# A change to a kernel

A Trainium2 kernel in Tile for eight cores. Each change is traced through the code before it is run; then its result is given, and at the end why.

## The inputs

From the reference program:

~~~python
kernel_name = 'mk_decoder_preln_d1_seqx_r4_6ab490'
~~~

The reference program's inputs, by name, type and shape, before any split over the cores:

~~~text
x: bfloat16 [8, 256, 512]
ctx_2048: bfloat16 [8, 256, 512]
L0_attn_w_qkv: bfloat16 [1536, 512]
L0_attn_w_out: bfloat16 [512, 512]
L0_xattn_encoding: bfloat16 [2, 1, 1, 512, 16]
L0_xattn_Wq: bfloat16 [256, 256]
L0_xattn_bq: bfloat16 [256]
L0_xattn_Wk: bfloat16 [256, 256]
L0_xattn_bk: bfloat16 [256]
L0_xattn_Wv: bfloat16 [256, 256]
L0_xattn_bv: bfloat16 [256]
L0_xattn_Wm: bfloat16 [256, 256]
L0_xattn_bm: bfloat16 [256]
L0_ffn_Wg: bfloat16 [16, 512]
L0_ffn_W1: bfloat16 [16, 352, 512]
L0_ffn_W3: bfloat16 [16, 352, 512]
L0_ffn_W2: bfloat16 [16, 512, 352]
L0_ffn_Ws1: bfloat16 [704, 512]
L0_ffn_Ws3: bfloat16 [704, 512]
L0_ffn_Ws2: bfloat16 [512, 704]
~~~

## The kernel

This version passes the check below. Lines that stand in the diff are not repeated here, as marked.

~~~python
from concourse import mybir
BF = mybir.dt.bfloat16
F16 = mybir.dt.float16
F32 = mybir.dt.float32
AF = mybir.ActivationFunctionType
ALU = mybir.AluOpType
AX = mybir.AxisListType
G8 = [list(range(8))]
IT = [(0, 128), (128, 128), (256, 96)]
def input_shard_spec():
    D = ("core_a", "core_b", "hbm")
    return {
        "x": (D, None, None),
        "ctx_2048": (D, None, None),
        "L0_ffn_W1": (D, None, None),
        "L0_ffn_W3": (D, None, None),
        "L0_ffn_W2": (D, None, None),
    }
def kernel(tc, ins, outs):
    nc = tc.nc
    out = outs[0]
    V, S, P, T = nc.vector, nc.scalar, nc.gpsimd, nc.tensor
    mm = T.matmul
    keep = tc.sbuf_pool(name="keep", bufs=1)
    keep_p = keep.__enter__()
    def kt(shape, dt, name):
        return keep_p.tile(shape, dt, name=name)
    identb = kt([128, 128], BF, "identb")
    identh = kt([128, 128], F16, "identh")
    for idt in (identh, identb):
        P.memset(idt[:], 0.0)
        P.affine_select(out=idt[:], in_=idt[:], pattern=[[-1, 128]], base=0, channel_multiplier=1,
                        compare_op=ALU.not_equal, fill=1.0)
    mhalf = kt([128, 1], F32, "mhalf")
    P.memset(mhalf[:], -0.5)
    everyA = kt([128, 8, 4352], BF, "everyA")
    mine2 = keep_p.tile([128, 2, 4352], BF, name="mine2", tag="mine")
    mineA, mineB = mine2[:, 0], mine2[:, 1]
    ws13T = kt([128, 4, 1408], BF, "ws13T")
    ws2T = kt([128, 6, 512], BF, "ws2T")
    wgT = kt([128, 4, 16], BF, "wgT")
    x2 = kt([128, 2, 512], F32, "x2")
# ... lines 43 to 58 stand in the diff
            return ps.tile(shape, dt, name=name, tag="s", bufs=2)
        def pA(shape, dt, name):
            return ps.tile(shape, dt, name=name, tag="acc", bufs=2)
        stage = everyA[:].rearrange("p r f -> p (r f)")
        xs = at.tile([128, 2, 512], BF, name="xs")
        nc.sync.dma_start(out=xs[:], in_=ins["x"][0].rearrange("(t p) d -> p t d", p=128))
        wqkv_n = stage[:, 0:6144].rearrange("p (t d) -> p t d", d=512)
        wv_ = ins["L0_attn_w_qkv"].rearrange("(t p) d -> p t d", p=128)
        for c in (0, 2, 1, 3, 4, 5):
            nc.sync.dma_start(out=wqkv_n[:, 2 * c:2 * c + 2], in_=wv_[:, 2 * c:2 * c + 2])
        wx = {}
        for w in ("Wk", "Wv", "Wq", "Wm"):
            wx[w] = at.tile([128, 2, 256], BF, name="n" + w)
        ctx = at.tile([128, 2, 512], BF, name="ctx")
        def ldx(w):
            nc.sync.dma_start(out=wx[w][:], in_=ins["L0_xattn_" + w].rearrange("(t p) d -> p t d", p=128))
        ldx("Wk")
        nc.sync.dma_start(out=ctx[:], in_=ins["ctx_2048"][0].rearrange("(t p) d -> p t d", p=128))
        encN = at.tile([128, 4, 2, 16], BF, name="encN")
        for s in range(2):
            nc.sync.dma_start(out=encN[:, :, s], in_=ins["L0_xattn_encoding"][s, 0, 0].rearrange("(t p) d -> p t d", p=128))
        bt = at.tile([128, 2, 4], BF, name="bt")
        for i, b in enumerate(("bq", "bk", "bv", "bm")):
            if i != 2:
                nc.sync.dma_start(out=bt[:, :, i], in_=ins["L0_xattn_" + b].rearrange("(t p) -> p t", p=128))
        for w in ("Wq", "Wv", "Wm"):
            ldx(w)
        wo_n = stage[:, 6144:8192].rearrange("p (t d) -> p t d", d=512)
        nc.sync.dma_start(out=wo_n, in_=ins["L0_attn_w_out"].rearrange("(t p) d -> p t d", p=128))
        bvb = at.tile([128, 256], BF, name="bvb")
        nc.sync.dma_start(out=bvb[:], in_=ins["L0_xattn_bv"][None, :].broadcast_to([128, 256]))
        wg_n = at.tile([16, 512], BF, name="wg_n")
        nc.sync.dma_start(out=wg_n[:], in_=ins["L0_ffn_Wg"][:, :])
        xn_ = []
        off = 8192
        for e in range(2):
            t3 = []
            for w in ("L0_ffn_W1", "L0_ffn_W3"):
                n = stage[:, off:off + 1536].rearrange("p (t d) -> p t d", d=512)
                off += 1536
                nc.sync.dma_start(out=n[:, 0:2], in_=ins[w][e, 0:256].rearrange("(t p) d -> p t d", p=128))
                nc.sync.dma_start(out=n[0:96, 2], in_=ins[w][e, 256:352])
                t3.append(n)
            n = stage[:, off:off + 1408].rearrange("p (t d) -> p t d", d=352)
            off += 1408
            nc.sync.dma_start(out=n, in_=ins["L0_ffn_W2"][e].rearrange("(t p) d -> p t d", p=128))
            t3.append(n)
            xn_.append(t3)
        ws_n = []
        for w in range(2):
            for half in range(2):
                n = at.tile([128, 3, 512], BF, name="nws", bufs=4)
                src = ins["L0_ffn_Ws%d" % (1, 3)[w]][352 * half:352 * half + 352]
                nc.sync.dma_start(out=n[:, 0:2], in_=src[0:256].rearrange("(t p) d -> p t d", p=128))
                nc.sync.dma_start(out=n[0:96, 2], in_=src[256:352])
# ... lines 114 to 205 stand in the diff
                v0 = base[:, :, :, 0]
                v1 = base[:, :, :, 1].rearrange("p b j (e f) -> p b j e f", f=2)
                P.affine_select(out=v0, in_=v0, pattern=[[-1, 2], [-2, 4], [-16, 16]], base=128 * ot - 8 * a,
                                channel_multiplier=1, compare_op=ALU.not_equal, fill=1.0)
                for f, (bs, val) in enumerate(((-16, -1.0), (0, 1.0))):
# ... lines 211 to 216 stand in the diff
                            channel_multiplier=1, compare_op=ALU.not_equal, fill=1.0)
# ... lines 218 to 345 stand in the diff
                mm(pl[:], lhsT=zT[:, k, 128 * t:128 * t + 128], rhs=wgT[:, k], start=(k == 0), stop=(k == 3))
            nmx = at.tile([128, 1], F32, name="nmx", bufs=2)
            V.tensor_reduce(out=nmx[:], in_=pl[:], axis=AX.X, op=ALU.max, negate=True)
            ex = at.tile([128, 4, 4], F32, name="ex", bufs=2)
            sm = at.tile([128, 1], F32, name="sm", bufs=2)
            S.activation(out=ex[:].rearrange("p a b -> p (a b)"), in_=pl[:], func=AF.Exp, bias=nmx[:, 0:1], accum_out=sm[:])
            V.reciprocal(sm[:], sm[:])
            gm = at.tile([128, 8], F32, name="gm", bufs=2)
            V.memset(gm[:, 4:8], -1.0)
            V.tensor_reduce(out=gm[:, 0:4], in_=ex[:], axis=AX.X, op=ALU.max)
            g8 = at.tile([128, 8], F32, name="g8", bufs=2)
            V.max(out=g8[:], in_=gm[:])
            V.tensor_scalar(out=gm[:, 0:4], in0=gm[:, 0:4], scalar1=g8[:, 1:2], scalar2=None, op0=ALU.is_ge)
            V.tensor_tensor(out=ex[:], in0=ex[:], in1=gm[:, 0:4].unsqueeze(2).broadcast_to([128, 4, 4]), op=ALU.mult)
            exf = ex[:].rearrange("p a b -> p (a b)")
            V.max(out=g8[:], in_=exf)
# ... lines 362 to 400 stand in the diff
            (recv,) = cc.sems
            inc = cc.remote_dma_broadcast_einops(everyB[:], mineB, remote_sem=recv, repeat="R p f -> S p R f")
            cc.wait_inc(recv, inc, acquire=[everyB[:]])
        combT = mo.tile([16, 256], F16, name="combT")
        pcT = pmo.tile([16, 256], F16, name="pcT", tag="u", bufs=6)
        for t in range(2):
            T.transpose(pcT[:, 128 * t:128 * t + 128], comb[:, t], identh[:])
        V.tensor_copy(combT[:], pcT[:])
        sel = mo.tile([16, 16, 128], F16, name="sel")
        P.memset(sel[:], 0.0)
        P.affine_select(out=sel[:], in_=sel[:], pattern=[[-1, 16], [0, 128]], base=0, channel_multiplier=1,
                        compare_op=ALU.not_equal, fill=1.0)
        cb = mo.tile([128, 16, 256], BF, name="cb")
        for e in range(0, 16, 2):
            pcb = pmo.tile([128, 2, 256], F32, name="pcb", tag="u", bufs=6)
            for ee in range(2):
                mm(pcb[:, ee], lhsT=sel[:, e + ee], rhs=combT[:], start=True, stop=True)
            (eS if e % 4 else eV)(cb[:, e:e + 2], pcb[:])
        yps = [pmo.tile([128, 512], F32, name="y%d" % t) for t in range(2)]
        units = []
        for half in range(2):
            for it in range(3):
                units.append((ws13T, 704 * half, ws2T[:, 3 * half + it], None, it))
        for e in range(16):
            ev = (everyA, everyB)[e // 8]
            v13 = ev[:, e % 8, 0:2816].rearrange("p (k i) -> p k i", k=4)
            for it in range(3):
                units.append((v13, 0, ev[:, e % 8, 2816 + 512 * it:2816 + 512 * it + 512], e, it))
        def eid(e):
            return 2 * (e % 8) + e // 8
        pend = None
        nU = len(units)
        def second(i, h):
            w13, off, w2, e, it = units[i]
            r = IT[it][1]
            for t in range(2):
                mm(yps[t][:], lhsT=h[0:r, 128 * t:128 * t + 128], rhs=w2[0:r], start=(i == 0), stop=(i == nU - 1))
        hs = []
        for i, (w13, off, w2, e, it) in enumerate(units):
            i0, r = IT[it]
            pu = pmo.tile([128, 2, 256], F32, name="pu", tag="u", bufs=6)
            for w in range(2):
                for k in range(4):
                    mm(pu[0:r, w], lhsT=w13[:, k, off + 352 * w + i0:off + 352 * w + i0 + r], rhs=zT[:, k], start=(k == 0), stop=(k == 3))
            sg = mo.tile([128, 256], BF, name="sg", bufs=3)
            S.activation(out=sg[0:r], in_=pu[0:r, 0], func=AF.Silu)
            h = mo.tile([128, 256], BF, name="h", bufs=4)
            V.tensor_tensor(out=h[0:r], in0=pu[0:r, 1], in1=sg[0:r], op=ALU.mult)
            if e is not None:
                V.tensor_tensor(out=h[0:r], in0=h[0:r], in1=cb[0:r, eid(e)], op=ALU.mult)
            hs.append(h)
            if i >= 2:
                second(i - 2, hs[i - 2])
        second(nU - 2, hs[nU - 2])
        second(nU - 1, hs[nU - 1])
        om = mo.tile([128, 1024], BF, name="om")
        allo = keep_p.tile([128, 8, 1024], BF, name="allo", tag="mine")
        for t in range(2):
            V.tensor_tensor(out=om[:, 512 * t:512 * t + 512], in0=yps[t][:], in1=x2[:, t], op=ALU.add)
        with tc.collective(replica_groups=G8, shared_outs=[allo[:]], sems=1) as cc:
            (recv,) = cc.sems
            inc = cc.remote_dma_broadcast_einops(allo[:], om[:], remote_sem=recv, repeat="R p f -> S p R f")
            cc.wait_inc(recv, inc, acquire=[allo[:]])
        for q in range(4):
            (nc.sync if q % 2 == 0 else nc.scalar).dma_start(
                out=out[2 * q:2 * q + 2].rearrange("r (t p) d -> p r t d", p=128),
                in_=allo[:, 2 * q:2 * q + 2].rearrange("p r (t d) -> p r t d", t=2))
    keep.__exit__(None, None, None)
~~~

## The check

Each version is built for the chip and then run in the instruction-level simulator with its race detector on. The run must end, and the outputs must be finite and agree with the reference within bounds. A version can fail by a data race, a semaphore race, a deadlock, NaN or inf, wrong values, a read of memory that it has not written, or a refusal by the build. The simulator fills memory that was never written with NaN and refuses most reads of bytes that still belong to an earlier tile. Tile gives a tile its slot at its first write; tiles of one tag take their slots in the order in which the code first writes them, while other ready work may be reordered; a deadlock over slots is found when the kernel is built.

## Change 1, to the kernel above

~~~diff
--- before.py
+++ after.py
@@ -43,16 +43,28 @@
     zT = kt([128, 4, 256], F16, "zT")
     comb = kt([128, 2, 16], F16, "comb")
     eV, eS = V.tensor_copy, S.copy
-    def layernorm(src, dst, pool, tag):
-        st = pool.tile([128, 6], F32, name="st" + tag, tag="lnst", bufs=2)
-        mv = pool.tile([128, 2], F32, name="mv" + tag, tag="lnmv", bufs=2)
-        rs = pool.tile([128, 1], F32, name="rs" + tag, tag="lnrs", bufs=2)
-        V.bn_stats(out=st[:], in_=src)
-        V.bn_aggr(out=mv[:], in_=st[:])
-        P.tensor_scalar(out=rs[:], in0=mv[:, 1:2], scalar1=1e-5, scalar2=None, op0=ALU.add)
-        P.tensor_tensor(out=rs[:], in0=rs[:], in1=mhalf[:], op=ALU.pow)
+    ET_ = mybir.EngineType
+    order = tc.manual_schedule(engines={ET_.PE, ET_.DVE, ET_.Activation, ET_.Pool})
+    def ln_stats(src_parts, pool, tag):
+        n = len(src_parts)
+        st = pool.tile([128, n, 6], F32, name="st" + tag, tag="lnst", bufs=4)
+        mv = pool.tile([128, 2], F32, name="mv" + tag, tag="lnmv", bufs=4)
+        for q, sp in enumerate(src_parts):
+            V.bn_stats(out=st[:, q], in_=sp)
+        V.bn_aggr(out=mv[:], in_=st[:].rearrange("p n s -> p (n s)"))
+        return mv
+    def ln_rstd(mv, pool, tag, negmean=False):
+        rs = pool.tile([128, 2], F32, name="rs" + tag, tag="lnrs", bufs=4)
+        P.tensor_scalar(out=rs[:, 1:2], in0=mv[:, 1:2], scalar1=1e-5, scalar2=None, op0=ALU.add)
+        P.tensor_tensor(out=rs[:, 0:1], in0=rs[:, 1:2], in1=mhalf[:], op=ALU.pow)
+        if negmean:
+            P.tensor_scalar(out=rs[:, 1:2], in0=mv[:, 0:1], scalar1=rs[:, 0:1], scalar2=-1.0, op0=ALU.mult, op1=ALU.mult)
+        return rs
+    def ln_apply(dst, src, mv, rs):
         V.tensor_scalar(out=dst, in0=src, scalar1=mv[:, 0:1], scalar2=rs[:, 0:1], op0=ALU.subtract, op1=ALU.mult)
-    with tc.sbuf_pool(name="at", bufs=1) as at, tc.psum_pool(name="ps", bufs=1) as ps:
+    def ln_apply_act(dst, src, rs):
+        S.activation(out=dst, in_=src, func=AF.Identity, scale=rs[:, 0:1], bias=rs[:, 1:2])
+    with tc.sbuf_pool(name="at", bufs=1) as at, tc.psum_pool(name="ps", bufs=1) as ps, order:
         def pm(shape, dt, name):
             return ps.tile(shape, dt, name=name, tag="m", bufs=2)
         def pS(shape, dt, name):
@@ -114,92 +126,8 @@
                 ws_n.append(n)
         ws2_n = at.tile([128, 4, 704], BF, name="nws2")
         nc.sync.dma_start(out=ws2_n[:], in_=ins["L0_ffn_Ws2"].rearrange("(t p) d -> p t d", p=128))
-        xn1 = at.tile([128, 2, 512], F16, name="xn1", tag="xn")
-        xnT = at.tile([128, 4, 256], F16, name="xnT")
-        for t in range(2):
-            layernorm(xs[:, t], xn1[:, t], at, "1")
-            tp = pA([128, 4, 128], F16, "tp")
-            for k in range(4):
-                T.transpose(tp[:, k], xn1[:, t, 128 * k:128 * k + 128], identh[:])
-            eV(xnT[:, :, 128 * t:128 * t + 128], tp[:])
-        wqkvT = [at.tile([128, 4, 256], BF, name="wqkvT", tag="t2k", bufs=6) for _ in range(6)]
-        for n_, c in enumerate((0, 2, 1, 3, 4, 5)):
-            tw = pS([128, 4, 256], BF, "tw")
-            for rr in range(2):
-                for k in range(4):
-                    T.transpose(tw[:, k, 128 * rr:128 * rr + 128], wqkv_n[:, 2 * c + rr, 128 * k:128 * k + 128], identb[:])
-            (eS if n_ % 3 == 1 else eV)(wqkvT[c][:], tw[:])
-        qk = at.tile([128, 4, 2, 256], BF, name="qk")
-        for g in range(4):
-            pq = pA([128, 2, 256], F32, "pq")
-            for w in range(2):
-                for k in range(4):
-                    mm(pq[:, w], lhsT=wqkvT[2 * w + g // 2][:, k, 128 * (g % 2):128 * (g % 2) + 128], rhs=xnT[:, k],
-                       start=(k == 0), stop=(k == 3))
-            (eS if g % 2 else eV)(qk[:, g], pq[:])
-        vaug = at.tile([128, 2, 16, 33], BF, name="vaug")
-        P.memset(vaug[:, :, :, 32:33], 1.0)
-        for t in range(2):
-            pv = pA([128, 512], F32, "pv")
-            for c in range(2):
-                for k in range(4):
-                    mm(pv[:, 256 * c:256 * c + 256], lhsT=xnT[:, k, 128 * t:128 * t + 128], rhs=wqkvT[4 + c][:, k],
-                       start=(k == 0), stop=(k == 3))
-            (eS if t else eV)(vaug[:, t, :, 0:32], pv[:].rearrange("p (h d) -> p h d", d=32))
-        woT = at.tile([128, 4, 512], BF, name="woT", tag="t4k")
-        for r in range(0, 4, 2):
-            tw = pm([128, 4, 256], BF, "two")
-            for rr in range(2):
-                for k in range(4):
-                    T.transpose(tw[:, k, 128 * rr:128 * rr + 128], wo_n[:, r + rr, 128 * k:128 * k + 128], identb[:])
-            eV(woT[:, :, 128 * r:128 * r + 256], tw[:])
-        yn = at.tile([128, 2, 512], BF, name="yn", tag="yx")
-        for half in range(2):
-            py = [pA([128, 8, 33], F32, "py") for _ in range(2)]
-            for hp in range(4):
-                h0 = half * 8 + hp * 2
-                sps = pS([128, 2, 512], F32, "sps")
-                for jj in range(2):
-                    h = h0 + jj
-                    g, j = h // 4, h % 4
-                    sl = slice(32 * j, 32 * j + 32)
-                    mm(sps[:, jj, 0:256], lhsT=qk[sl, g, 1, 0:128], rhs=qk[sl, g, 0, 0:256], start=True, stop=True,
-                       tile_position=(32 * j, 0))
-                    mm(sps[:, jj, 256:384], lhsT=qk[sl, g, 1, 128:256], rhs=qk[sl, g, 0, 128:256], start=True, stop=True,
-                       tile_position=(32 * j, 0))
-                pt = at.tile([128, 2, 3, 128], BF, name="pt", bufs=3)
-                S.activation(out=pt[:].rearrange("p a b c -> p a (b c)"), in_=sps[:, :, 0:384], func=AF.Exp, scale=32 ** -0.5)
-                pd = pt[:, :, 0:3:2]
-                P.affine_select(out=pd, in_=pd, pattern=[[0, 2], [0, 2], [1, 128]], base=0,
-                                channel_multiplier=-1, compare_op=ALU.is_ge, fill=0.0)
-                for jj in range(2):
-                    h = h0 + jj
-                    hh = hp * 2 + jj
-                    mm(py[0][:, hh], lhsT=pt[:, jj, 0], rhs=vaug[:, 0, h], start=True, stop=True)
-                    mm(py[1][:, hh], lhsT=pt[:, jj, 1], rhs=vaug[:, 0, h], start=True, stop=False)
-                    mm(py[1][:, hh], lhsT=pt[:, jj, 2], rhs=vaug[:, 1, h], start=False, stop=True)
-            for t in range(2):
-                rec = at.tile([128, 8, 1], F32, name="rec", bufs=2)
-                V.reciprocal(rec[:], py[t][:, :, 32:33])
-                V.tensor_tensor(out=yn[:, t, 256 * half:256 * half + 256].rearrange("p (h d) -> p h d", d=32),
-                                in0=py[t][:, :, 0:32], in1=rec[:].broadcast_to([128, 8, 32]), op=ALU.mult)
-        yT = at.tile([128, 4, 256], BF, name="yT")
-        x1 = x2
-        xn2 = at.tile([128, 2, 512], F16, name="xn2", tag="xn")
-        for t in range(2):
-            tp = pA([128, 4, 128], BF, "tpy")
-            for k in range(4):
-                T.transpose(tp[:, k], yn[:, t, 128 * k:128 * k + 128], identb[:])
-            (eS if t else eV)(yT[:, :, 128 * t:128 * t + 128], tp[:])
-            po = pA([128, 512], F32, "po")
-            for k in range(4):
-                mm(po[:], lhsT=yT[:, k, 128 * t:128 * t + 128], rhs=woT[:, k], start=(k == 0), stop=(k == 3))
-            V.tensor_tensor(out=x1[:, t], in0=po[:], in1=xs[:, t], op=ALU.add)
-            layernorm(x1[:, t], xn2[:, t], at, "2")
         permQ = at.tile([128, 2, 4, 4, 2, 16], BF, name="permQ")
-        P.memset(permQ[:], 0.0)
-        dup = at.tile([128, 4, 2, 16], F16, name="dup")
-        ones2 = at.tile([128, 2, 32], BF, name="ones2")
+        V.memset(permQ[:], 0.0)
         for ot in range(2):
             for a in range(2):
                 base = permQ[:, ot, 2 * a:2 * a + 2]
@@ -211,6 +139,14 @@
                     vv = v1[:, :, :, :, f]
                     P.affine_select(out=vv, in_=vv, pattern=[[-1, 2], [-2, 4], [-32, 8]], base=128 * ot - 8 * a + bs,
                                     channel_multiplier=1, compare_op=ALU.not_equal, fill=val)
+        permQf = permQ[:].rearrange("p t g j s d -> p t (g j s d)")
+        xn1 = at.tile([128, 2, 512], F16, name="xn1", tag="xn")
+        xnT = at.tile([128, 4, 256], F16, name="xnT")
+        mvs = [ln_stats([xs[:, t]], at, "1") for t in range(2)]
+        rss = [ln_rstd(mvs[t], at, "1") for t in range(2)]
+        dup = at.tile([128, 4, 2, 16], F16, name="dup")
+        vaug = at.tile([128, 2, 16, 33], BF, name="vaug")
+        P.memset(vaug[:, :, :, 32:33], 1.0)
         P.tensor_copy(dup[:].rearrange("p j s d -> p (j s d)"), identh[:])
         for s in range(2):
             P.affine_select(out=dup[:, :, s], in_=dup[:, :, s], pattern=[[-32, 4], [-1, 16]], base=-16 * (1 - s),
@@ -218,128 +154,395 @@
         encA = at.tile([128, 4, 4, 32], BF, name="encA")
         for r in range(4):
             P.tensor_copy(encA[:, :, r], encN[:].rearrange("p t s d -> p t (s d)"))
+        ones2 = at.tile([128, 2, 32], BF, name="ones2")
         P.memset(ones2[:], 0.0)
         P.memset(ones2[:, 0, 0:16], 1.0)
         P.memset(ones2[:, 1, 16:32], 1.0)
-        wL = {}
-        pr = permQ[:].rearrange("p t g j s d -> p t (g j s d)")
-        for w in ("Wk", "Wq"):
-            wL[w] = at.tile([128, 2, 512], BF, name="L" + w)
-            for k in range(2):
+        vp = at.tile([128, 4, 16, 32], BF, name="vp")
+        P.memset(vp[:], 0.0)
+        wmA = at.tile([128, 2, 2, 8, 16], BF, name="wmA")
+        wbv = at.tile([128, 2, 256], F32, name="wbv")
+        from collections import deque
+        todo, late = deque(), deque()
+        def flush():
+            while late:
+                late.popleft()()
+        def bg(n=1):
+            for _ in range(n):
+                flush()
+                if todo:
+                    todo.popleft()()
+        wL = {w: at.tile([128, 2, 512], BF, name="L" + w) for w in ("Wk", "Wq")}
+        def permute_w(w, k, ev):
+            def f():
                 tw = pm([128, 512], F32, "twx")
                 for ot in range(2):
-                    mm(tw[:], lhsT=wx[w][:, ot, 128 * k:128 * k + 128], rhs=pr[:, ot], start=(ot == 0), stop=(ot == 1))
-                (eS if k else eV)(wL[w][:, k], tw[:])
-        pb = pm([128, 4, 2], F32, "pb")
-        for g in range(4):
-            for ot in range(2):
-                mm(pb[:, g], lhsT=permQ[:, ot, g].rearrange("p j s d -> p (j s d)"), rhs=bt[:, ot, 0:2], start=(ot == 0), stop=(ot == 1))
+                    mm(tw[:], lhsT=wx[w][:, ot, 128 * k:128 * k + 128], rhs=permQf[:, ot], start=(ot == 0), stop=(ot == 1))
+                late.append(lambda: ev(wL[w][:, k], tw[:]))
+            return f
         bcol = at.tile([128, 4, 2], F32, name="bcol")
-        eV(bcol[:], pb[:])
-        te = pm([128, 512], BF, "te")
-        for t in range(4):
-            T.transpose(te[:, 128 * t:128 * t + 128], encA[:, t].rearrange("p r d -> p (r d)"), identb[:])
         ET = at.tile([128, 512], BF, name="ET")
-        eV(ET[:], te[:])
+        def bias_rot():
+            pb = pm([128, 4, 2], F32, "pb")
+            for g in range(4):
+                for ot in range(2):
+                    mm(pb[:, g], lhsT=permQ[:, ot, g].rearrange("p j s d -> p (j s d)"), rhs=bt[:, ot, 0:2], start=(ot == 0), stop=(ot == 1))
+            te = pm([128, 512], BF, "te")
+            for t in range(4):
+                T.transpose(te[:, 128 * t:128 * t + 128], encA[:, t].rearrange("p r d -> p (r d)"), identb[:])
+            late.append(lambda: eV(bcol[:], pb[:]))
+            late.append(lambda: eV(ET[:], te[:]))
         kx = at.tile([128, 4, 512], F16, name="kx")
-        for g in range(4):
-            pk = pm([128, 512], F32, "pk")
+        t12 = {}
+        def kx1(g):
+            def f():
+                pk = pm([128, 512], F32, "pk")
+                t12[g] = at.tile([128, 512], F16, name="t12", bufs=2)
+                for k in range(2):
+                    mm(pk[:], lhsT=wL["Wk"][:, k, 128 * g:128 * g + 128], rhs=ctx[:, k], start=(k == 0), stop=(k == 1))
+                late.append(lambda: V.scalar_tensor_tensor(out=t12[g][:], in0=pk[:], scalar=bcol[:, g, 1:2], in1=ET[:], op0=ALU.add, op1=ALU.mult))
+            return f
+        def kx2(g, ev):
+            def f():
+                pk = pm([128, 512], F32, "pk2")
+                mm(pk[:], lhsT=dup[:].rearrange("p j s d -> p (j s d)"), rhs=t12[g][:], start=True, stop=True)
+                late.append(lambda: ev(kx[:, g], pk[:]))
+            return f
+        wvT = at.tile([128, 2, 256], BF, name="wvT")
+        def wv_t():
+            tw = pm([128, 2, 256], BF, "twv")
             for k in range(2):
-                mm(pk[:], lhsT=wL["Wk"][:, k, 128 * g:128 * g + 128], rhs=ctx[:, k], start=(k == 0), stop=(k == 1))
-            t12 = at.tile([128, 512], F16, name="t12", bufs=2)
-            V.scalar_tensor_tensor(out=t12[:], in0=pk[:], scalar=bcol[:, g, 1:2], in1=ET[:], op0=ALU.add, op1=ALU.mult)
-            pk2 = pm([128, 512], F32, "pk2")
-            mm(pk2[:], lhsT=dup[:].rearrange("p j s d -> p (j s d)"), rhs=t12[:], start=True, stop=True)
-            (eS if g % 2 else eV)(kx[:, g], pk2[:])
-        tw = pm([128, 2, 256], BF, "twv")
-        for k in range(2):
+                for o in range(2):
+                    T.transpose(tw[:, k, 128 * o:128 * o + 128], wx["Wv"][:, o, 128 * k:128 * k + 128], identb[:])
+            late.append(lambda: eV(wvT[:], tw[:]))
+        def v_proj(mt, evs):
+            def f():
+                pv = pm([128, 2, 256], F32, "pvx")
+                for m2 in range(2):
+                    for k in range(2):
+                        mm(pv[:, m2], lhsT=ctx[:, k, 128 * (mt + m2):128 * (mt + m2) + 128], rhs=wvT[:, k], start=(k == 0), stop=(k == 1))
+                def ev():
+                    for m2 in range(2):
+                        for b in range(2):
+                            evs[b](vp[:, mt + m2].rearrange("p (hh b) c -> p b hh c", b=2)[:, b, :, 16 * b:16 * b + 16],
+                                   pv[:, m2].rearrange("p (d hh b) -> p b hh d", d=16, b=2)[:, b])
+                late.append(ev)
+            return f
+        wmT = at.tile([128, 2, 256], BF, name="wmT")
+        def wm_pool():
             for o in range(2):
-                T.transpose(tw[:, k, 128 * o:128 * o + 128], wx["Wv"][:, o, 128 * k:128 * k + 128], identb[:])
-        wvT = at.tile([128, 2, 256], BF, name="wvT")
-        eV(wvT[:], tw[:])
-        vp = at.tile([128, 4, 16, 32], BF, name="vp")
-        P.memset(vp[:], 0.0)
-        for mt in range(0, 4, 2):
-            pv = pm([128, 2, 256], F32, "pvx")
-            for m2 in range(2):
+                for a in range(2):
+                    P.tensor_copy(wmA[:, o, a], wx["Wm"][:, o].rearrange("p (d a j) -> p a j d", d=16, a=2)[:, a])
+            for o in range(2):
+                P.tensor_tensor(out=wbv[:, o], in0=wx["Wm"][:, o], in1=bvb[:], op=ALU.mult)
+        def wm_t():
+            tw = pm([128, 2, 256], BF, "twm")
+            for a in range(2):
+                for o in range(2):
+                    T.transpose(tw[:, a, 128 * o:128 * o + 128], wmA[:, o, a].rearrange("p j d -> p (j d)"), identb[:])
+            late.append(lambda: eV(wmT[:], tw[:]))
+        woT = at.tile([128, 4, 512], BF, name="woT", tag="t4k")
+        def wo_t(r, ev):
+            def f():
+                tw = pm([128, 4, 256], BF, "two")
+                for rr in range(2):
+                    for k in range(4):
+                        T.transpose(tw[:, k, 128 * rr:128 * rr + 128], wo_n[:, r + rr, 128 * k:128 * k + 128], identb[:])
+                late.append(lambda: ev(woT[:, :, 128 * r:128 * r + 256], tw[:]))
+            return f
+        def wg_t():
+            tw = pm([128, 4, 16], BF, "twg")
+            for k in range(4):
+                T.transpose(tw[:, k], wg_n[:, 128 * k:128 * k + 128], identb[0:16, 0:16])
+            late.append(lambda: eV(wgT[:], tw[:]))
+        def e13(mine, nat, k):
+            def f():
+                tw = pm([128, 2, 352], BF, "tw1")
+                for w in range(2):
+                    for it, (i0, r) in enumerate(IT):
+                        T.transpose(tw[:, w, i0:i0 + r], nat[w][0:r, it, 128 * k:128 * k + 128], identb[0:r, 0:r])
+                late.append(lambda: eV(mine[:, 704 * k:704 * k + 704], tw[:].rearrange("p w i -> p (w i)")))
+            return f
+        def e2(mine, nat, it):
+            def f():
+                i0, r = IT[it]
+                tw = pm([128, 512], BF, "tw2")
+                for k in range(4):
+                    T.transpose(tw[0:r, 128 * k:128 * k + 128], nat[2][:, k, i0:i0 + r], identb[:])
+                late.append(lambda: eV(mine[0:r, 2816 + 512 * it:2816 + 512 * it + 512], tw[0:r]))
+            return f
+        def share_a():
+            with tc.collective(replica_groups=G8, shared_outs=[everyA[:]], sems=1) as cc:
+                (recv,) = cc.sems
+                inc = cc.remote_dma_broadcast_einops(everyA[:], mineA, remote_sem=recv, repeat="R p f -> S p R f")
+                cc.wait_inc(recv, inc, acquire=[everyA[:]])
+        def ws13(w, half, k):
+            def f():
+                n = ws_n[2 * w + half]
+                tw = pm([128, 2, 352], BF, "twsh")
+                for kk in range(2):
+                    for it, (i0, r) in enumerate(IT):
+                        T.transpose(tw[:, kk, i0:i0 + r], n[0:r, it, 128 * (k + kk):128 * (k + kk) + 128], identb[0:r, 0:r])
+                late.append(lambda: eV(ws13T[:, k:k + 2, 704 * half + 352 * w:704 * half + 352 * w + 352], tw[:]))
+            return f
+        def ws2(half, it):
+            def f():
+                i0, r = IT[it]
+                tw = pm([128, 512], BF, "tws2")
+                for k in range(4):
+                    T.transpose(tw[0:r, 128 * k:128 * k + 128], ws2_n[:, k, 352 * half + i0:352 * half + i0 + r], identb[:])
+                late.append(lambda: eV(ws2T[0:r, 3 * half + it], tw[0:r]))
+            return f
+        todo.extend([permute_w("Wk", 0, eV), permute_w("Wk", 1, eS), bias_rot, kx1(0), wv_t, kx2(0, eS), kx1(1),
+                     permute_w("Wq", 0, eV), kx2(1, eS), permute_w("Wq", 1, eS), wo_t(0, eV), v_proj(0, (eV, eS)), wo_t(2, eV), v_proj(2, (eV, eV)),
+                     kx1(2), kx1(3), kx2(2, eV), kx2(3, eS), wm_t, wg_t])
+        expA = [e13(mineA, xn_[0], k) for k in range(4)] + [e2(mineA, xn_[0], it) for it in range(3)]
+        expB = [e13(mineB, xn_[1], k) for k in range(4)] + [e2(mineB, xn_[1], it) for it in range(3)]
+        expS = [ws13(w, h, k) for w in range(2) for h in range(2) for k in (0, 2)] + [ws2(h, it) for h in range(2) for it in range(3)]
+        P.memset(mineA[96:128, 3840:4352], 0.0)
+        P.memset(mineB[96:128, 3840:4352], 0.0)
+        wqkvT = [at.tile([128, 4, 256], BF, name="wqkvT", tag="t2k", bufs=6) for _ in range(6)]
+        qk = at.tile([128, 4, 2, 256], BF, name="qk")
+        def TW(c, ev):
+            tw = pm([128, 4, 256], BF, "tw")
+            for rr in range(2):
+                for k in range(4):
+                    T.transpose(tw[:, k, 128 * rr:128 * rr + 128], wqkv_n[:, 2 * c + rr, 128 * k:128 * k + 128], identb[:])
+            ev(wqkvT[c][:], tw[:])
+        def QK(g, ev):
+            pq = pS([128, 2, 256], F32, "pq")
+            for w in range(2):
+                for k in range(4):
+                    mm(pq[:, w], lhsT=wqkvT[2 * w + g // 2][:, k, 128 * (g % 2):128 * (g % 2) + 128], rhs=xnT[:, k],
+                       start=(k == 0), stop=(k == 3))
+            ev(qk[:, g], pq[:])
+        def VP(c, ev):
+            pv = pm([128, 2, 256], F32, "pv")
+            for t in range(2):
+                for k in range(4):
+                    mm(pv[:, t], lhsT=xnT[:, k, 128 * t:128 * t + 128], rhs=wqkvT[4 + c][:, k], start=(k == 0), stop=(k == 3))
+            ev(vaug[:, :, 8 * c:8 * c + 8, 0:32], pv[:].rearrange("p t (h d) -> p t h d", d=32))
+        pts_ = {}
+        def SC(u):
+            sps = pS([128, 2, 512], F32, "sps")
+            for jj in range(2):
+                h = 2 * u + jj
+                g, j = h // 4, h % 4
+                sl = slice(32 * j, 32 * j + 32)
+                mm(sps[:, jj, 0:256], lhsT=qk[sl, g, 1, 0:128], rhs=qk[sl, g, 0, 0:256], start=True, stop=True, tile_position=(32 * j, 0))
+            for jj in range(2):
+                h = 2 * u + jj
+                g, j = h // 4, h % 4
+                sl = slice(32 * j, 32 * j + 32)
+                mm(sps[:, jj, 256:384], lhsT=qk[sl, g, 1, 128:256], rhs=qk[sl, g, 0, 128:256], start=True, stop=True,
+                   tile_position=(32 * j, 0))
+            pt = at.tile([128, 2, 3, 128], BF, name="pt", bufs=4)
+            S.activation(out=pt[:].rearrange("p a b c -> p a (b c)"), in_=sps[:, :, 0:384], func=AF.Exp, scale=32 ** -0.5)
+            pd = pt[:, :, 0:3:2]
+            P.affine_select(out=pd, in_=pd, pattern=[[0, 2], [0, 2], [1, 128]], base=0,
+                            channel_multiplier=-1, compare_op=ALU.is_ge, fill=0.0)
+            pts_[u] = pt
+        pys = {}
+        def AVs(u):
+            half, hp = u // 4, u % 4
+            if hp == 0:
+                pys[half] = [pA([128, 8, 33], F32, "py") for _ in range(2)]
+            py, pt = pys[half], pts_.pop(u)
+            for jj in range(2):
+                h, hh = 2 * u + jj, hp * 2 + jj
+                mm(py[0][:, hh], lhsT=pt[:, jj, 0], rhs=vaug[:, 0, h], start=True, stop=True)
+                mm(py[1][:, hh], lhsT=pt[:, jj, 1], rhs=vaug[:, 0, h], start=True, stop=False)
+                mm(py[1][:, hh], lhsT=pt[:, jj, 2], rhs=vaug[:, 1, h], start=False, stop=True)
+        yn = at.tile([128, 2, 512], BF, name="yn", tag="yx")
+        yT = at.tile([128, 4, 256], BF, name="yT")
+        def norm_y(half):
+            for t in range(2):
+                py = pys[half][t]
+                rec = at.tile([128, 8, 1], F32, name="rec", bufs=2)
+                V.reciprocal(rec[:], py[:, :, 32:33])
+                V.tensor_tensor(out=yn[:, t, 256 * half:256 * half + 256].rearrange("p (h d) -> p h d", d=32),
+                                in0=py[:, :, 0:32], in1=rec[:].broadcast_to([128, 8, 32]), op=ALU.mult)
+        def y_t(half, ev):
+            tp = pm([128, 2, 256], BF, "tpy")
+            for t in range(2):
                 for k in range(2):
-                    mm(pv[:, m2], lhsT=ctx[:, k, 128 * (mt + m2):128 * (mt + m2) + 128], rhs=wvT[:, k], start=(k == 0), stop=(k == 1))
-            for m2 in range(2):
-                for b in range(2):
-                    (eS if b else eV)(vp[:, mt + m2].rearrange("p (hh b) c -> p b hh c", b=2)[:, b, :, 16 * b:16 * b + 16],
-                                      pv[:, m2].rearrange("p (d hh b) -> p b hh d", d=16, b=2)[:, b])
-        wmA = at.tile([128, 2, 2, 8, 16], BF, name="wmA")
-        for o in range(2):
-            for a in range(2):
-                P.tensor_copy(wmA[:, o, a], wx["Wm"][:, o].rearrange("p (d a j) -> p a j d", d=16, a=2)[:, a])
-        tw = pm([128, 2, 256], BF, "twm")
-        for a in range(2):
-            for o in range(2):
-                T.transpose(tw[:, a, 128 * o:128 * o + 128], wmA[:, o, a].rearrange("p j d -> p (j d)"), identb[:])
-        wmT = at.tile([128, 2, 256], BF, name="wmT")
-        eV(wmT[:], tw[:])
-        wbv = at.tile([128, 2, 256], F32, name="wbv")
-        cst = at.tile([128, 2], F32, name="cst")
-        for o in range(2):
-            P.tensor_tensor(out=wbv[:, o], in0=wx["Wm"][:, o], in1=bvb[:], op=ALU.mult)
-        V.tensor_reduce(out=cst[:], in_=wbv[:], axis=AX.X, op=ALU.add)
-        V.tensor_tensor(out=cst[:], in0=cst[:], in1=bt[:, :, 3], op=ALU.add)
-        tw = pm([128, 4, 16], BF, "twg")
-        for k in range(4):
-            T.transpose(tw[:, k], wg_n[:, 128 * k:128 * k + 128], identb[0:16, 0:16])
-        eV(wgT[:], tw[:])
+                    T.transpose(tp[:, k, 128 * t:128 * t + 128], yn[:, t, 256 * half + 128 * k:256 * half + 128 * k + 128], identb[:])
+            ev(yT[:, 2 * half:2 * half + 2], tp[:])
+        TW(0, eV)
+        TW(2, eS)
+        for t in range(2):
+            ln_apply(xn1[:, t], xs[:, t], mvs[t], rss[t])
+        for t in range(2):
+            tp = pA([128, 4, 128], F16, "tp")
+            for k in range(4):
+                T.transpose(tp[:, k], xn1[:, t, 128 * k:128 * k + 128], identh[:])
+            (eS if t else eV)(xnT[:, :, 128 * t:128 * t + 128], tp[:])
+        TW(4, eV)
+        QK(0, eV)
+        QK(1, eS)
+        TW(1, eV)
+        SC(0)
+        TW(3, eV)
+        SC(1)
+        VP(0, eV)
+        QK(2, eV)
+        AVs(0)
+        SC(2)
+        QK(3, eV)
+        AVs(1)
+        SC(3)
+        TW(5, eV)
+        bg(1)
+        AVs(2)
+        SC(4)
+        VP(1, eV)
+        bg(1)
+        AVs(3)
+        SC(5)
+        norm_y(0)
+        bg(2)
+        AVs(4)
+        SC(6)
+        bg(2)
+        y_t(0, eV)
+        AVs(5)
+        SC(7)
+        bg(2)
+        AVs(6)
+        bg(2)
+        wm_pool()
+        AVs(7)
+        norm_y(1)
+        bg(1)
+        y_t(1, eV)
+        bg(2)
+        xn2 = at.tile([128, 2, 512], F16, name="xn2", tag="xn")
+        pos = []
+        flush()
+        for t in range(2):
+            po = pA([128, 512], F32, "po")
+            for k in range(4):
+                mm(po[:], lhsT=yT[:, k, 128 * t:128 * t + 128], rhs=woT[:, k], start=(k == 0), stop=False)
+            mm(po[:], lhsT=identb[:], rhs=xs[:, t], start=False, stop=True)
+            pos.append(po)
+        mvs = [ln_stats([pos[t][:]], at, "2") for t in range(2)]
+        rss = [ln_rstd(mvs[t], at, "2", negmean=(t == 1)) for t in range(2)]
+        bg(2)
+        ln_apply(xn2[:, 0], pos[0][:], mvs[0], rss[0])
+        ln_apply_act(xn2[:, 1], pos[1][:], rss[1])
+        bg(2)
         qx = at.tile([128, 4, 512], F16, name="qx", tag="t4k")
-        for g in range(4):
-            pq = pA([128, 512], F32, "pqx")
+        def q_proj(g):
+            pq = pm([128, 512], F32, "pqx")
             for k in range(2):
                 mm(pq[:], lhsT=wL["Wq"][:, k, 128 * g:128 * g + 128], rhs=xn2[:, k], start=(k == 0), stop=(k == 1))
             V.scalar_tensor_tensor(out=qx[:, g], in0=pq[:], scalar=bcol[:, g, 0:1], in1=ET[:], op0=ALU.add, op1=ALU.mult)
+        xhl = at.tile([128, 2, 2, 512], BF, name="xhl")
+        cst = at.tile([128, 2], F32, name="cst")
+        def x1_split():
+            V.tensor_reduce(out=cst[:], in_=wbv[:], axis=AX.X, op=ALU.add)
+            V.tensor_tensor(out=cst[:], in0=cst[:], in1=bt[:, :, 3], op=ALU.add)
+            for t in range(2):
+                V.tensor_scalar(out=x2[:, t], in0=pos[t][:], scalar1=cst[:, t:t + 1], scalar2=None, op0=ALU.add)
+                P.tensor_copy(xhl[:, t, 0], x2[:, t])
+                P.tensor_tensor(out=xhl[:, t, 1], in0=x2[:, t], in1=xhl[:, t, 0], op=ALU.subtract)
         X = at.tile([128, 2, 512], BF, name="X", tag="yx")
-        for a in range(2):
-            for nh in range(2):
-                ns = slice(256 * nh, 256 * nh + 256)
-                nd = pA([128, 2, 256], F32, "nd")
-                for b in range(2):
-                    g = 2 * a + b
-                    for mp in range(2):
-                        pts = []
-                        for jp in range(2):
-                            sps = pS([128, 2, 2, 256], F32, "spx")
-                            for mi in range(2):
-                                mt = 2 * mp + mi
-                                for jj in range(2):
-                                    j = 2 * jp + jj
-                                    sl = slice(32 * j, 32 * j + 32)
-                                    mm(sps[:, jj, mi], lhsT=kx[sl, g, 128 * mt:128 * mt + 128], rhs=qx[sl, g, ns], start=True, stop=True,
-                                       tile_position=(32 * j, 0))
-                            pt = at.tile([128, 2, 2, 256], BF, name="ptx", tag="t2k", bufs=6)
-                            S.activation(out=pt[:], in_=sps[:], func=AF.Exp, scale=0.25)
-                            pts.append(pt)
-                        for mi in range(2):
-                            mt = 2 * mp + mi
-                            for w in range(2):
-                                for j in range(4):
-                                    h = 8 * a + 2 * j + b
-                                    lw = vp[:, mt, h] if w == 0 else ones2[:, b]
-                                    mm(nd[32 * j:32 * j + 32, w], lhsT=lw, rhs=pts[j // 2][:, j % 2, mi],
-                                       start=(b == 0 and mt == 0 and w == 0), stop=(b == 1 and mt == 3 and w == 1),
-                                       tile_position=(0, 32 * j), skip_group_check=True)
-                rec = at.tile([128, 256], F32, name="recx", bufs=2)
-                V.reciprocal(rec[:], nd[:, 1])
-                V.tensor_tensor(out=X[:, a, ns], in0=nd[:, 0], in1=rec[:], op=ALU.mult)
+        steps = [(a, nh, b, mp) for a in range(2) for nh in range(2) for b in range(2) for mp in range(2)]
+        ptx = {}
+        nds = {}
+        def scores(i):
+            a, nh, b, mp = steps[i]
+            g = 2 * a + b
+            ns = slice(256 * nh, 256 * nh + 256)
+            ptx[i] = []
+            for jp in range(2):
+                sps = pS([128, 2, 2, 256], F32, "spx")
+                for mi in range(2):
+                    mt = 2 * mp + mi
+                    for jj in range(2):
+                        j = 2 * jp + jj
+                        sl = slice(32 * j, 32 * j + 32)
+                        mm(sps[:, jj, mi], lhsT=kx[sl, g, 128 * mt:128 * mt + 128], rhs=qx[sl, g, ns], start=True, stop=True,
+                           tile_position=(32 * j, 0))
+                pt = at.tile([128, 2, 2, 256], BF, name="ptx", tag="t2k", bufs=6)
+                S.activation(out=pt[:], in_=sps[:], func=AF.Exp, scale=0.25)
+                ptx[i].append(pt)
+        def av(i):
+            a, nh, b, mp = steps[i]
+            if b == 0 and mp == 0:
+                nds[a, nh] = pA([128, 2, 256], F32, "nd")
+            nd = nds[a, nh]
+            pts = ptx.pop(i)
+            for mi in range(2):
+                mt = 2 * mp + mi
+                for w in range(2):
+                    for j in range(4):
+                        h = 8 * a + 2 * j + b
+                        lw = vp[:, mt, h] if w == 0 else ones2[:, b]
+                        mm(nd[32 * j:32 * j + 32, w], lhsT=lw, rhs=pts[j // 2][:, j % 2, mi],
+                           start=(b == 0 and mt == 0 and w == 0), stop=(b == 1 and mt == 3 and w == 1),
+                           tile_position=(0, 32 * j), skip_group_check=True)
+        def norm_x(a, nh):
+            ns = slice(256 * nh, 256 * nh + 256)
+            nd = nds.pop((a, nh))
+            rec = at.tile([128, 256], F32, name="recx", bufs=2)
+            V.reciprocal(rec[:], nd[:, 1])
+            V.tensor_tensor(out=X[:, a, ns], in0=nd[:, 0], in1=rec[:], op=ALU.mult)
+        flush()
+        q_proj(0)
+        scores(0)
+        q_proj(1)
+        x1_split()
+        todo.extend(expA)
+        todo.extend(expB)
+        todo.append(share_a)
+        todo.extend(expS)
+        for i in range(1, 16):
+            scores(i)
+            if i in (2, 3):
+                q_proj(i)
+            bg(2)
+            av(i - 1)
+            a, nh, b, mp = steps[i - 1]
+            if b == 1 and mp == 1:
+                norm_x(a, nh)
+        while todo:
+            bg(1)
+        flush()
         zn = at.tile([128, 2, 512], F16, name="zn", tag="xn")
+        pox = []
+        def wm_proj(nh):
+            ns = slice(256 * nh, 256 * nh + 256)
+            for o in range(2):
+                if nh == 0:
+                    pox.append(pS([128, 512], F32, "pox"))
+                for hl in range(2):
+                    mm(pox[o][:, ns], lhsT=identb[:], rhs=xhl[:, o, hl, ns], start=(hl == 0), stop=False)
+                for a in range(2):
+                    mm(pox[o][:, ns], lhsT=wmT[:, a, 128 * o:128 * o + 128], rhs=X[:, a, ns], start=False, stop=(a == 1))
+        av(15)
+        wm_proj(0)
+        norm_x(1, 1)
+        st = at.tile([128, 2, 2, 6], F32, name="st3")
         for o in range(2):
-            po = pA([128, 512], F32, "pox")
-            for nh in range(2):
-                ns = slice(256 * nh, 256 * nh + 256)
-                for a in range(2):
-                    mm(po[:, ns], lhsT=wmT[:, a, 128 * o:128 * o + 128], rhs=X[:, a, ns], start=(a == 0), stop=(a == 1))
-            V.scalar_tensor_tensor(out=x2[:, o], in0=po[:], scalar=cst[:, o:o + 1], in1=x1[:, o], op0=ALU.add, op1=ALU.add)
-            layernorm(x2[:, o], zn[:, o], at, "3")
+            V.bn_stats(out=st[:, o, 0], in_=pox[o][:, 0:256])
+        wm_proj(1)
+        mvs, rss = [], []
+        for o in range(2):
+            mv = at.tile([128, 2], F32, name="mv3", tag="lnmv", bufs=4)
+            V.bn_stats(out=st[:, o, 1], in_=pox[o][:, 256:512])
+            V.bn_aggr(out=mv[:], in_=st[:, o].rearrange("p n s -> p (n s)"))
+            mvs.append(mv)
+            rss.append(ln_rstd(mv, at, "3", negmean=(o == 1)))
+        ln_apply(zn[:, 0], pox[0][:], mvs[0], rss[0])
+        ln_apply_act(zn[:, 1], pox[1][:], rss[1])
+        for o in range(2):
             tp = pA([128, 4, 128], F16, "tpz")
             for k in range(4):
                 T.transpose(tp[:, k], zn[:, o, 128 * k:128 * k + 128], identh[:])
             (eS if o else eV)(zT[:, :, 128 * o:128 * o + 128], tp[:])
+        eS(x2[:, 0], pox[0][:])
+        eS(x2[:, 1], pox[1][:])
         for t in range(2):
             pl = pm([128, 16], F32, "pl")
             for k in range(4):
@@ -362,39 +565,6 @@
             mk = at.tile([128, 16], F32, name="mk", bufs=2)
             V.tensor_scalar(out=mk[:], in0=exf, scalar1=g8[:, 3:4], scalar2=sm[:, 0:1], op0=ALU.is_ge, op1=ALU.mult)
             V.tensor_tensor(out=comb[:, t], in0=exf, in1=mk[:], op=ALU.mult)
-        for e, mine in ((0, mineA), (1, mineB)):
-            P.memset(mine[96:128, 3840:4352], 0.0)
-            nat = xn_[e]
-            for k in range(4):
-                tw = pm([128, 2, 352], BF, "tw1")
-                for w in range(2):
-                    for it, (i0, r) in enumerate(IT):
-                        T.transpose(tw[:, w, i0:i0 + r], nat[w][0:r, it, 128 * k:128 * k + 128], identb[0:r, 0:r])
-                eV(mine[:, 704 * k:704 * k + 704], tw[:].rearrange("p w i -> p (w i)"))
-            for it, (i0, r) in enumerate(IT):
-                tw = pm([128, 512], BF, "tw2")
-                for k in range(4):
-                    T.transpose(tw[0:r, 128 * k:128 * k + 128], nat[2][:, k, i0:i0 + r], identb[:])
-                eV(mine[0:r, 2816 + 512 * it:2816 + 512 * it + 512], tw[0:r])
-        with tc.collective(replica_groups=G8, shared_outs=[everyA[:]], sems=1) as cc:
-            (recv,) = cc.sems
-            inc = cc.remote_dma_broadcast_einops(everyA[:], mineA, remote_sem=recv, repeat="R p f -> S p R f")
-            cc.wait_inc(recv, inc, acquire=[everyA[:]])
-        for w in range(2):
-            for half in range(2):
-                n = ws_n[2 * w + half]
-                for k in range(0, 4, 2):
-                    tw = pm([128, 2, 352], BF, "twsh")
-                    for kk in range(2):
-                        for it, (i0, r) in enumerate(IT):
-                            T.transpose(tw[:, kk, i0:i0 + r], n[0:r, it, 128 * (k + kk):128 * (k + kk) + 128], identb[0:r, 0:r])
-                    eV(ws13T[:, k:k + 2, 704 * half + 352 * w:704 * half + 352 * w + 352], tw[:])
-        for half in range(2):
-            for it, (i0, r) in enumerate(IT):
-                tw = pm([128, 512], BF, "tws2")
-                for k in range(4):
-                    T.transpose(tw[0:r, 128 * k:128 * k + 128], ws2_n[:, k, 352 * half + i0:352 * half + i0 + r], identb[:])
-                eV(ws2T[0:r, 3 * half + it], tw[0:r])
     with tc.sbuf_pool(name="mo", bufs=1, reuse_waits="tile") as mo, tc.psum_pool(name="pm", bufs=1, reuse_waits="tile") as pmo:
         everyB = mo.tile([128, 8, 4352], BF, name="everyB")
         with tc.collective(replica_groups=G8, shared_outs=[everyB[:]], sems=1) as cc:
~~~

### Trace

1. The hunks, in order.
 - Hunk 1 replaces `layernorm` with `ln_stats`, `ln_rstd`, `ln_apply` and `ln_apply_act` (tags lnst, lnmv, lnrs, now bufs=4). It adds `tc.manual_schedule` over PE, DVE, Activation and Pool.
 - Hunk 2 moves the self-attention block and makes `permQ`'s memset a DVE one.
 - Hunk 3 moves `dup`, `vaug` and the LN1 statistics.
 - Hunk 4 turns the cross-attention preparation, expert transposes and shared-weight transposes into closures. They run through `todo`, and their evictions through `late`. It adds `xhl`, folds residuals into PSUM through `identb`, and moves `share_a` into the loop.
 - Hunk 5 deletes the old expert block.

2. Space. PSUM: tag "m" has two one-bank tiles, "acc" two one-bank tiles, "s" two tiles of `[128,2,512]` F32 (two banks each). That is 2+2+4 = 8 banks, as the geometry allows.
 SBUF, `keep`: everyA 69632, mine 17408, ws13T 11264, ws2T 6144, x2 4096, zT 2048, the rest about 740; near 111330 bytes.
 SBUF, `at`: loads xs 2048, wx 4096, ctx 2048, encN/bt/bvb/wg_n 1824, nws 12288, nws2 5632 give 27936. permQ, xn, xnT (2048 each), t2k 12288, qk 4096, vaug 2112, t4k 4096, yx 2048, yT 2048 and pt 4·1536 = 6144 bring 66912. rec, dup, ones2, encA 1472; wL 4096; bcol+ET 1056; kx 4096; t12 2048; wvT 1024; vp 4096; wmA, wmT, wbv, cst 4128; xhl 4096; recx 2048 bring 94972. LN and gate scraps add about 1100, near 96100.
 The total is near 207400 bytes. The Trainium skill on SBUF gives about 208 KiB usable, 212992 bytes. It fits, by about 5.5 KB.

3. Can the fixed order deadlock over "m"? A deferred eviction holds a slot until the next `flush`, so the question is whether PE ever needs a third tile first.
 - First `bg(1)`: `permute_w("Wk",0)` holds one. `VP(1,eV)` takes the other and evicts at once. The next `bg(1)` flushes before `permute_w("Wk",1)`.
 - `bg(2)` after `norm_y(0)`: flush, `bias_rot` takes two (`pb`, `te`), flush evicts both, `kx1(0)` takes one.
 - Next `bg(2)`: `wv_t`, flush, `kx2(0)` held; then `y_t(0,eV)` takes the second and evicts. One held plus one.
 - Before `y_t(1,eV)` only `wo_t(0)` is held. The following `bg(2)` runs `v_proj(0)`, then `wo_t(2)`.
 - In the loop, `q_proj(2)` at i=2 finds only `wm_t` held, and `q_proj(3)` at i=3 finds one expert tile held.
 The maximum is two, and every release precedes the third claim in program order. No cycle.

4. Tags "acc" and "s". `tp` twice, then py half 0 at `AVs(0)`. Half 1 is claimed at `AVs(4)`, after `norm_y(0)`. `po` twice comes after `norm_y(1)` and is held until `x1_split()`, which precedes `av(0)` and its `nd`. `nd` is replaced at `av(4)`, after `norm_x(0,0)` at i=4. `tpz` follows `norm_x(1,1)`. For "s", `pox` claims both slots after `scores(15)`; the Exp reads that free them are earlier on ACT. Closed.

5. SBUF tags. `ptx` shares t2k (6) with wqkvT, whose last reader is `VP(1)`, before `scores(0)`. `scores(i)` precedes `av(i-1)`, so at most 4 ptx are live. `pt` has 4 slots and at most two are live. `qx` takes `woT`'s slot after the `po` matmuls; X takes `yn`'s after `y_t(1)`. `t12`: tiles 2 and 3 follow `kx2(0)` and `kx2(1)`. lnmv and lnrs see six allocations over four slots, and the first pair dies at the xn1 apply. Closed.

6. Is each closure's result ready when read? `kx1(0)` uses wL["Wk"], `bcol` and `ET`: the flush after `bias_rot` precedes its deferred `scalar_tensor_tensor`. `woT`: `wo_t(2)`'s eviction comes from the `flush()` before the `po` loop. kx g=0 and 1 are flushed before `scores(0)`; g=2 by the `flush()` before `q_proj(0)`; g=3 by i=1, first read at i=12. qx g=2 and 3 are written at i=2 and 3, first read at i=8. `v_proj(2)` is flushed before `av(0)`. `wmT` is flushed at i=2. `wgT` and the experts drain through `while todo` and `flush()`.

7. Self-attention. `SC(4)` reads qk g=2, written by `QK(2)` after `TW(1)` and `TW(3)`. `SC(6)` reads g=3 from `QK(3)`. `AVs(0)` needs vaug heads 0–1 from `VP(0)`; `AVs(4)` needs head 8 from `VP(1)`. `VP` lays `pv[:, t]` out as 256 columns, which fit `8*c:8*c+8` heads. `y_t` puts chunk k of a half at `2*half+k`. The reordered `SC` still writes each sps bank jj from one row tile. All indices agree.

8. Values. `po` gains `mm(po[:], lhsT=identb[:], rhs=xs[:, t], start=False, stop=True)`, equal to yW+xs in fp32. `x1_split` stores po+cst in x2; `xhl` holds a bf16 high part and remainder, about 16 bits, and `wm_proj` adds both before the projection. `pox` is then x1+cst+projection, the old x2. `eS(x2[:, 0], pox[0][:])` stores it for the MoE. The variance path keeps +1e-5 and pow −0.5. `ln_apply_act` computes x·rstd − mean·rstd, its bias from `scalar1=rs[:, 0:1], scalar2=-1.0`, and `negmean` is set for exactly t=1 and o=1. Expert selection could flip only on a near-tie, with zn already F16. The error is far below F16 rounding.

9. PSUM flags and banks in `pox`. `wm_proj(0)` completes columns 0:256; `wm_proj(1)` issues start=True on 256:512 of the same bank. The Trainium skill on PSUM says such a start clears bits and not data, and the first group never accumulates again. Could `V.bn_stats(... pox[o][:, 0:256])` collide with that PE write? Both touch one bank of one tile, and Tile serialises same-bank accesses of two engines. Closed.

10. Engine legality. Pool reads `mv`, `rs`, `x2`, `wx` and `bvb`, all SBUF. DVE instructions take one PSUM tensor: `in0=pk[:]` with `in1=ET[:]`, `in0=pos[t][:]` with an SBUF scalar. `bn_stats` sees 512 or 256 columns; `bn_aggr` gets 6 or 12. Matmuls with `identb` have bf16 on both sides. `bt[:, :, 2]` stays unwritten, but only `0:2` and 3 are read.

11. `share_a`. `stage` aliases `everyA`, so every local read must precede the exchange. Counting from i=1: kx2(3), wm_t, wg_t, seven expA, seven expB, then `share_a` as the 18th item, second of `bg(2)` at i=9. The flush before it issues the last mineB eviction. wqkv_n and wo_n were read earlier, and `expS` reads ws_n and ws2_n only. All cores take the same order, and `wait_inc(recv, inc, acquire=[everyA[:]])` is unchanged. How the collective sits inside a manual schedule is not printed; that is the residual risk.

12. Weighing. No slot cycle, no unwritten read and no changed sum was found. The riskiest new access is the broadcast over `everyA` in mid-loop, closed by the `todo` order that puts `share_a` after all of expA and expB. The next risk is the deferred "m" evictions, closed by `flush()` at the head of each `bg` trip. The forecast is a pass.

Verdict before the run: it passes the check (chance of passing: 77 in 100).

### Result

The version passed the check.

## Why change 1 passed

A near version read memory that it had not written, or went out of bounds:

~~~text
concourse.bass_interp.WorkerFailure: Worker process crashed during simulation: 1 (exit code 1), 2 (exit code 1), 3 (exit code 1), 4 (exit code 1), 5 (exit code 1), 6 (exit code 1), 7 (exit code 1), 8 (exit code 1)
Worker 1 raised RuntimeError: Attempt to read data for sbuf tensor woT_267 (id: 59) accessed memory that's partially uninitialized
(The other workers' errors are in this exception's `raised`, and on stderr.)
~~~

From that version to this one:

~~~diff
--- before.py
+++ after.py
@@ -194,8 +194,9 @@
             late.append(lambda: eV(ET[:], te[:]))
         kx = at.tile([128, 4, 512], F16, name="kx")
-        t12 = [at.tile([128, 512], F16, name="t12", bufs=2) for g in range(4)]
+        t12 = {}
         def kx1(g):
             def f():
                 pk = pm([128, 512], F32, "pk")
+                t12[g] = at.tile([128, 512], F16, name="t12", bufs=2)
                 for k in range(2):
                     mm(pk[:], lhsT=wL["Wk"][:, k, 128 * g:128 * g + 128], rhs=ctx[:, k], start=(k == 0), stop=(k == 1))
@@ -229,5 +230,5 @@
             return f
         wmT = at.tile([128, 2, 256], BF, name="wmT")
-        def wm_t():
+        def wm_pool():
             for o in range(2):
                 for a in range(2):
@@ -235,4 +236,5 @@
             for o in range(2):
                 P.tensor_tensor(out=wbv[:, o], in0=wx["Wm"][:, o], in1=bvb[:], op=ALU.mult)
+        def wm_t():
             tw = pm([128, 2, 256], BF, "twm")
             for a in range(2):
@@ -409,4 +411,5 @@
         AVs(6)
         bg(2)
+        wm_pool()
         AVs(7)
         norm_y(1)
@@ -416,4 +419,5 @@
         xn2 = at.tile([128, 2, 512], F16, name="xn2", tag="xn")
         pos = []
+        flush()
         for t in range(2):
             po = pA([128, 512], F32, "po")
@@ -485,4 +489,5 @@
             V.reciprocal(rec[:], nd[:, 1])
             V.tensor_tensor(out=X[:, a, ns], in0=nd[:, 0], in1=rec[:], op=ALU.mult)
+        flush()
         q_proj(0)
         scores(0)
@@ -490,7 +495,7 @@
         x1_split()
         todo.extend(expA)
+        todo.extend(expB)
         todo.append(share_a)
         todo.extend(expS)
-        todo.extend(expB)
         for i in range(1, 16):
             scores(i)
~~~

The easiest place to break was the output projection. Every eviction of a background closure now waits in `late` until `flush` runs, and `bg` flushes only before each closure, so its last closure's eviction stays pending. In the code, the `bg(2)` after `y_t(1, eV)` runs items 12 and 13 of `todo`: `v_proj(0, (eV, eS))` and `wo_t(2, eV)`. The latter's copy into `woT[:, :, 128 * r:128 * r + 256]` with r = 2, columns 256 to 511, is then only queued. The next lines multiply by `rhs=woT[:, k]`, all 512 columns.

The standalone `flush()` before `for t in range(2): po = ...` issues that copy first. The near version lacked it, so the copy would have come only with the next `bg(2)`, after the projection. Half of `woT` was then unwritten at the read, which the message reports as `woT_267` "partially uninitialized". A read written before its write in program order has no producer to wait for. That follows from the code; the message names the tile but not the reading matmul, and the `po` one is the only reader of `woT` in the code.

The slots of tag "m" hold as well: one deferred tile plus one evicted at once, or the two deferred tiles of `bias_rot`, never exceed `bufs=2`. `share_a` stays behind the reads of `stage` because it is eighteenth in the loop's queue.

On a chip. No chip run of this version is shown, and a pass in the simulator leaves that open.

The trace in hindsight. The forecast was right. Step 6 decided it: "`wo_t(2)`'s eviction comes from the `flush()` before the `po` loop", the line that the near version lacked.

Step 2 says the buffers "bring 94972"; its listed items sum to 95072, which still fits. Step 6 says kx g=3 is "first read at i=12"; the steps order gives g = 3 first at i = 10, still after its write at i = 1. Step 6 also has `wgT` and the experts drain through `while todo`; by the queue `wgT` is evicted at i = 2 and the last expert tile at i = 9, and only the last two closures of `expS` are left for `while todo`. Step 12 closes the deferred evictions by "`flush()` at the head of each `bg` trip"; that holds for the slots of tag "m", but for the read of `woT` it is not enough: the near version had that flush too, and the standalone one was needed.

The pass settles step 11's doubt about the collective inside the manual schedule, for the simulator.

To carry over. When evictions are deferred into a queue flushed only ahead of the next background job, check at each foreground read that a flush stands between the last job writing that buffer and the read.
